# A change to a kernel

A Trainium2 kernel in raw Bass for eight cores. Each change is traced through the code before it is run; then its result is given, and at the end why.

## The inputs

From the reference program:

~~~python
kernel_name = 'mk_recurrent_d2_jaxref_r8_78a5b9'
~~~

The reference program's inputs, by name, type and shape, before any split over the cores:

~~~text
L0_attn_x: float32 [8, 512, 128]
L0_attn_in_proj_w: float32 [384, 128]
L0_attn_conv_w: float32 [256, 1, 4]
L0_attn_conv_b: float32 [256]
L0_attn_x_proj_w: float32 [128, 256]
L0_attn_dt_proj_w: float32 [256, 256]
L0_attn_dt_proj_b: float32 [256]
L0_attn_A_log: float32 [256, 64]
L0_attn_D: float32 [256]
L0_attn_out_proj_w: float32 [128, 256]
L0_ffn_in_proj_w: float32 [384, 128]
L0_ffn_in_proj_b: float32 [384]
L0_ffn_out_proj_w: float32 [128, 128]
L0_ffn_out_proj_b: float32 [128]
L0_ffn_ln1_g: float32 [128]
L0_ffn_ln1_b: float32 [128]
L0_ffn_ln2_g: float32 [128]
L0_ffn_ln2_b: float32 [128]
L0_ffn_w_group: float32 [128, 4]
L0_ffn_b_group: float32 [4]
L0_ffn_w_expert: float32 [4, 128, 2]
L0_ffn_b_expert: float32 [4, 2]
L0_ffn_w1: float32 [8, 128, 256]
L0_ffn_b1: float32 [8, 256]
L0_ffn_w2: float32 [8, 256, 128]
L0_ffn_b2: float32 [8, 128]
L1_attn_W_qkv: float32 [384, 128]
L1_attn_W_proj: float32 [128, 128]
L1_attn_b_proj: float32 [128]
L1_ffn_gate_w: float32 [15, 128]
L1_ffn_fc1_w: float32 [15, 256, 128]
L1_ffn_fc1_b: float32 [15, 256]
L1_ffn_geglu_mult: float32 [15, 128]
L1_ffn_fc2_w: float32 [15, 128, 128]
L1_ffn_fc2_b: float32 [15, 128]
L1_ffn_s_fc1_w: float32 [512, 128]
L1_ffn_s_fc1_b: float32 [512]
L1_ffn_s_geglu_mult: float32 [256]
L1_ffn_s_fc2_w: float32 [128, 256]
L1_ffn_s_fc2_b: float32 [128]
~~~

## The kernel

This version passes the check below. Parts that the changes do not touch are left out, as marked.

~~~python
from contextlib import ExitStack
from concourse import mybir
F32 = mybir.dt.float32
F32R = mybir.dt.float32r
ALU = mybir.AluOpType
ACT = mybir.ActivationFunctionType
AX = mybir.AxisListType.X
P = 128
CORES = 8
S = 512
T = S // P
H = 2
TH = T // H
SH = S // H
NH, HD = 16, 8
NG = NH // 4
DI = 256
E0, G0 = 8, 4
F0 = 256
E1, F1 = 15, 128
FS = 256
H1, HD1 = 4, 32
EPS = 1e-5
LN2 = 0.6931471805599453
SCALE = float(HD) ** -0.5
DECAY, GAIN = 0.9, 0.1
KS = 3 * HD
# ... lines 28 to 45 stand in the diff
           "gexp": 10, "expert": 11, "eexp": 12, "comb": 13, "cturn": 17, "cT": 18, "bias": 19}
POST_SLOTS = [1.5, 1.0]
POST0 = [ITEMS * (NG - 1) + OUTPUT + 3, ITEMS * (NI - 1) + OUTPUT + 3]
TAIL_AT = {"stats2": 0, "z2": 2, "gain": 3, "tanh": 4, "w": 5, "ws": 6, "stats3": 7, "xn1": 9, "turn4": 10, "xT1": 10,
           "logits1": 12, "lsub": 11, "lexp": 14}
GATE1_AT = {"lsum": 12, "score": 15, "top8": 17, "rep": 18, "mask": 18, "tsum": 19, "comb": 21, "cturn1": 23, "cT1": 23,
            "bias1": 27}
SPLIT1 = [ATT_END - 8 + 2 * i for i in range(1 + (E1 + 1) // 2)]
TAIL_SLOTS = [1.0, 1.5]
DOWN0 = 3
TAIL0 = [MOE0[0][-1] + 4, MOE0[1][-1] + 4]
GATE1 = [TAIL0[0] - 1, TAIL0[1] + 14]
RING, DOWN, ADD = 3, 5, 6
# ... lines 59 to 64 left out
class Uses:
    def __init__(self, made, read, names):
        self.made, self.read = made, read
        self.at = {n: i for i, n in enumerate(names)}
    def start(self, name):
        return self.at[name]
    def full(self, name):
        return self.at[name] + 1
class Steps:
    def __init__(self, sem, names):
        self.sem = sem
# ... lines 76 to 88 stand in the diff
        at.append((GATE1[h] + GATE1_AT["cturn1"], f"cT1_{h}"))
# ... lines 90 to 95 stand in the diff
V = {}
for _name, _width in VEC:
    V[_name] = sum(w for n, w in VEC[:len(V)])
NVEC = sum(w for _, w in VEC)
ROWS = ["ln1_g", "ln1_b", "ln2_g", "ln2_b", "gate_b", "bo", "bp", "sb"]
# ... lines 101 to 103 left out
TAIL = ["stats2", "moments2", "eps2", "rstd2", "z2", "gain", "bias", "tanh", "half", "w", "ws", "x_new",
        "stats3", "moments3", "eps3", "rstd3", "xn1"]
GATE1_STEPS = ["lmax", "lexp", "lsum", "lrec", "score", "top8", "top3", "rep", "mask", "tw", "tsum", "tsum_eps", "trec", "comb"]
FIN = ["gated", "w", "out"]
CONSTS = ["pad", "mhalf", "v_zero", "v_ones", "up", "bv_wide", "decay", "ebase", "lg", "m8v", "lv"]
SETUP = ["dt_half", "w_out0"]
def build(nc, d, out):
    with ExitStack() as ctx:
        def sb(name, shape, dt=F32):
            return ctx.enter_context(nc.sbuf_tensor(name, shape, dt))
        def sem(name):
            return ctx.enter_context(nc.semaphore(name))
        def flat(ap):
            return ap.rearrange("p a n -> p (a n)")
        w_k = sb("w_k", [P, NG, P])
        w_q = sb("w_q", [P, NG, P])
        w_v = sb("w_v", [P, P])
        w_in0 = sb("w_in0", [P, DI + P])
# ... lines 122 to 133 left out
        sfc2 = sb("sfc2", [P, 2, P])
# ... lines 135 to 148 left out
        xT = sb("xT", [P, S])
# ... lines 150 to 152 left out
        stack_a = sb("stack_a", [P, 2, S], F32R)
        qs = sb("qs", [P, NG, S], F32R)
        ks = sb("ks", [P, NG, S], F32R)
        qm = sb("qm", [P, 2, 4, SH], F32R)
        qx = sb("qx", [P, 2, 4, SH], F32R)
        v_aug = sb("v_aug", [P, T, NH, 32])
        nm = sb("nm", [P, 2, TH, 4])
        pad = sb("pad", [P, TH, P])
        probs = sb("probs", [P, 8, S])
# ... lines 162 to 165 left out
        up = sb("up", [P, 2, S + 3])
# ... lines 167 to 174 left out
        z1 = sb("z1", [P, TH, P])
# ... lines 176 to 211 left out
        bank = [ctx.enter_context(nc.psum_tensor(f"bank{i}", [P, S], F32)) for i in range(8)]
        ps_m, ps_t = bank[0:2], bank[2:4]
        ps_o, ps_a, ps_b, ps_c = bank[4:8]
        ps_g = bank[2:5]
        ps_y = bank[0:2]
# ... lines 217 to 220 left out
        w_in, w_val = sem("w_in"), sem("w_val")
# ... lines 222 to 224 left out
        w_lin1 = sem("w_lin1")
        w_ffn1 = sem("w_ffn1")
        ga = Uses(sem("ga_made"), sem("ga_read"), GA_USES)
        gb = Uses(sem("gb_made"), sem("gb_read"), GB_USES)
        gc = Uses(sem("gc_made"), sem("gc_read"), gc_uses())
# ... lines 230 to 239 stand in the diff
        s_made, s_read = sem("s_made"), sem("s_read")
        pieces = sem("pieces")
        t_made, exp_done = sem("t_made"), sem("exp_done")
        pv_done, ot_made = sem("pv_done"), sem("ot_made")
        rden_done = sem("rden_done")
# ... lines 245 to 249 left out
        z_made, z_sb, y_made, y_read = (sem(n) for n in ("z_made", "z_sb", "y_made", "y_read"))
# ... lines 251 to 255 left out
        scaled1 = sem("scaled1")
        out_sem = sem("out_sem")
        def col(name, i=0, n=P):
            return vec[0:n, V[name] + i:V[name] + i + 1]
        def wide(name, n):
            return vec[:, V[name]:V[name] + n]
# ... lines 262 to 286 left out
        def fc1_pair(i):
            return flat(fc1[:, 2 * i:min(2 * i + 2, E1), :])
        def fc1_pair_hi(i):
            t = (qs, ks)[i // NG]
            return t[:, i % NG, 0:2 * F1 * min(2, E1 - 2 * i)]
        def fc1_pair_lo(i):
            t = (qm, qx)[i // NG][:].rearrange("p a r n -> p (a r n)")
            lo = 4 * F1 * (i % NG)
            return t[:, lo:lo + 2 * F1 * min(2, E1 - 2 * i)]
        def unit_weights(u, i):
            if u < 2:
                lo = i * FS + u * P
                return stack_a[:, 0, lo:lo + P], stack_a[:, 1, lo:lo + P]
            e = u - 2
            lo = e % 2 * 2 * F1 + i * F1
            return fc1_pair_hi(e // 2)[:, lo:lo + F1], fc1_pair_lo(e // 2)[:, lo:lo + F1]
# ... lines 303 to 309 stand in the diff
        block = program.__enter__()
        @block.sync
        def _(sp):
            xr = d["x"].rearrange("b (t p) d -> b p t d", p=P)[0]
            sp.dma_start(half(x_all, 0), half(xr, 0)).then_inc(x_in[0], 16)
            sp.dma_start(w_k[:], d["w_k"]).then_inc(w_stack, 16)
            sp.dma_start(vec[:], d["vec"]).then_inc(w_vec, 16)
            sp.dma_start(w_in0[:], d["w_in0"]).then_inc(w_in, 16)
            sp.dma_start(w_v[:], d["w_v"]).then_inc(w_val, 16)
            for dst, name in ((w_o0, "w_o0"), (w_gate0, "w_gate0"), (b2, "b2"), (fb2, "fc2_b")):
                sp.dma_start(dst[:], d[name]).then_inc(w_early, 16)
            sp.dma_start(rows[:], d["rows"].partition_broadcast(P)).then_inc(w_early, 16)
            for dst, name in ((w_dt, "w_dt"), (w_out0, "w_out0")):
                sp.dma_start(dst[:], d[name]).then_inc(w_ssm, 16)
            for dst, name in ((w1, "w1"), (w2, "w2")):
                sp.dma_start(dst[:], d[name]).then_inc(w_moe0, 16)
            for dst, name in ((w_qkv1, "w_qkv1"), (w_proj1, "w_proj1"), (w_gate1, "w_gate1"), (block1, "block1")):
                sp.dma_start(dst[:], d[name]).then_inc(w_lin1, 16)
            for dst, name in ((sfc1, "sfc1"), (sfc2, "sfc2"), (fc1, "fc1"), (fc2, "fc2")):
                sp.dma_start(dst[:], d[name]).then_inc(w_ffn1, 16)
# ... lines 330 to 334 left out
        @block.tensor
        def _(pe):
            def turn(dst, src, n):
                for t in range(n):
                    mm = pe.transpose(dst[:, t * P:(t + 1) * P], src[:, t * P:(t + 1) * P], ident[:])
# ... lines 340 to 362 stand in the diff
                turn(ps_c, flat(pad), TH).then_inc(gc.made, 1)
            def scores(j):
                n, kt, rp = j // ITEMS, j % ITEMS // 2, j % 2
# ... lines 366 to 376 stand in the diff
                pe.wait_ge(exp_done, ITEMS * n + 2 * kt + 2)
                if n == 0 and kt == 0:
                    pe.wait_ge(v_read, 1)
                if n >= 1 and kt == 0:
                    pe.wait_ge(ot_made, n)
                for r in range(4):
                    mm = pe.matmul(ps_o[32 * r:32 * r + 32, 0:SH], v_aug[:, kt, 4 * g + r, :],
                                   probs[:, 2 * kt + r // 2, r % 2 * SH:(r % 2 + 1) * SH], start=(kt == 0), stop=(kt == T - 1))
                mm.then_inc(pv_done, 1)
            def ssm_at(s):
                for i in range(2):
                    if s == AT[f"z{i}"]:
# ... lines 389 to 394 stand in the diff
                        pe.matmul(ps_a[:], w_dt[:, 1, i * P:(i + 1) * P], uc[:, 1, :], start=False, stop=True).then_inc(ga.made, 1)
                if s == AT["p"]:
                    pe.wait_ge(ssm_gu, 2)
                    pe.wait_ge(setup.sem, setup.after("w_out0"))
                    pe.wait_ge(ga.read, ga.start("p"))
                    pe.matmul(ps_a[:], w_out0[:, 0, :], gu[:, 0, :], start=True, stop=False)
                if s == AT["p"] + SECOND:
                    pe.matmul(ps_a[:], w_out0[:, 1, :], gu[:, 1, :], start=False, stop=True).then_inc(ga.made, 1)
                if s == AT["res"]:
                    pe.wait_ge(ga.read, ga.start("res"))
                    pe.matmul(ps_a[:], w_in0[:, DI:DI + P], xT[:], start=True, stop=True).then_inc(ga.made, 1)
                if s == AT["s_turn"]:
                    pe.wait_ge(ga.read, ga.full("res"))
                    turn(ps_a, sT, T).then_inc(ga.made, 1)
            def post_at(h, p):
                c, ps = post[h], ps_b
# ... lines 411 to 416 stand in the diff
                    for t in range(TH):
                        mm = pe.matmul(ps[:, t * P:(t + 1) * P], o_nT[:, t * P:(t + 1) * P], w_o0[:], start=True, stop=True)
                    mm.then_inc(gb.made, 1)
                if p == POST_AT["turn2"]:
                    pe.wait_ge(c.sem, c.after("z"))
                    pe.wait_ge(gb.read, gb.start(f"turn2_{h}"))
                    turn(ps, flat(z1), TH).then_inc(gb.made, 1)
                if p == POST_AT["logits"]:
                    pe.wait_ge(gb.read, gb.start(f"logits_{h}"))
                    n = G0 + E0
                    for t in range(TH):
                        mm = pe.matmul(ps[:, n * t:n * (t + 1)], x1T[:, h, t * P:(t + 1) * P], w_gate0[:], start=True, stop=True)
                    mm.then_inc(gb.made, 1)
                if p == POST_AT["cturn"]:
                    pe.wait_ge(c.sem, c.after("second"))
                    pe.wait_ge(gb.read, gb.start(f"cturn_{h}"))
                    for t in range(TH):
                        mm = pe.transpose(ps[0:E0, t * P:(t + 1) * P], comb[:, h, t].rearrange("p g e -> p (g e)"), ident[:])
                    mm.then_inc(gb.made, 1)
                if p == POST_AT["bias"]:
                    pe.wait_ge(gb.read, gb.start(f"bias_{h}"))
                    for t in range(TH):
                        mm = pe.matmul(ps[:, t * P:(t + 1) * P], cT[:, h, t * P:(t + 1) * P], b2[:], start=True, stop=True)
                    mm.then_inc(gb.made, 1)
            def expert_up(h, e):
                k = h * E0 + e
                if e == 0:
# ... lines 444 to 455 stand in the diff
                mm.then_inc(z_made, 1)
            def expert_down(h, e):
                k = h * E0 + e
                pe.wait_ge(z_sb, 2 * (k + 1))
                if k == 0:
                    pe.wait_ge(s_read, ITEMS * NI)
                if k >= 2:
                    pe.wait_ge(y_read, k - 1)
                for t in range(TH):
                    for c in range(2):
                        mm = pe.matmul(ps_y[k % 2][:, t * P:(t + 1) * P], hz[:, k % 2, c, t * P:(t + 1) * P], w2[:, e, c, :],
                                       start=(c == 0), stop=(c == 1))
                mm.then_inc(y_made, 1)
# ... lines 469 to 473 left out
            def tail_at(h, p):
# ... lines 475 to 479 left out
                if p == TAIL_AT["logits1"]:
# ... lines 481 to 483 left out
                    for t in range(TH):
                        mm = pe.matmul(ps_a[:, E1 * t:E1 * (t + 1)], xT1[:, h, t * P:(t + 1) * P], w_gate1[:], start=True, stop=True)
                    mm.then_inc(ga.made, 1)
            def gate1_at(h, p):
                if p == GATE1_AT["cturn1"]:
                    pe.wait_ge(gate1[h].sem, gate1[h].after("comb"))
                    pe.wait_ge(gc.read, gc.start(f"cT1_{h}"))
                    for t in range(TH):
                        mm = pe.transpose(ps_c[0:E1, t * P:(t + 1) * P], comb1[:, TH * h + t, :], ident[:])
                    mm.then_inc(gc.made, 1)
                if p == GATE1_AT["bias1"]:
                    pe.wait_ge(gc.read, gc.start(f"bias1_{h}"))
                    for t in range(TH):
                        mm = pe.matmul(ps_c[:, t * P:(t + 1) * P], cT1[:, h, t * P:(t + 1) * P], fb2[:], start=True, stop=True)
                    mm.then_inc(gc.made, 1)
            def lin_at(h, p):
# ... lines 500 to 502 left out
                if p == LIN_AT["kv"]:
                    pe.wait_ge(gb.read, gb.start(f"lkv_{h}"))
                    for t in range(TH):
                        mm = pe.matmul(ps_b[:, 2 * P * t:2 * P * (t + 1)], xT1[:, h, t * P:(t + 1) * P], w_qkv1[:, P:3 * P],
                                       start=True, stop=True)
                    mm.then_inc(gb.made, 1)
            def lin_end_at(p):
                if p == LIN2_AT["vk"]:
                    pe.wait_ge(gb.read, gb.start("vk"))
                    pe.wait_ge(consts.sem, consts.after("lv"))
                    for t in range(T):
                        mm = pe.matmul(ps_b[:, 0:P + 1], lk[:, t, :], lv[:, t, 0:P + 1], start=(t == 0), stop=(t == T - 1))
                    mm.then_inc(gb.made, 1)
                for h in range(H):
                    if p == LIN2_AT["num"] + 2 * h:
                        pe.wait_ge(gb.read, gb.start(f"num_{h}"))
                        for t in range(TH):
                            n = P + H1
                            tt = TH * h + t
                            mm = pe.matmul(ps_b[:, n * t:n * (t + 1)], lqT[:, tt * P:(tt + 1) * P], kvx[:], start=True, stop=True)
# ... lines 523 to 527 left out
                    if p == LIN2_AT["pr"] + 2 * h:
                        pe.wait_ge(gc.read, gc.full(f"loT_{h}"))
                        pe.wait_ge(gb.read, gb.start(f"pr_{h}"))
                        for t in range(TH):
                            tt = TH * h + t
                            mm = pe.matmul(ps_b[:, t * P:(t + 1) * P], l_oT[:, tt * P:(tt + 1) * P], w_proj1[:], start=True, stop=True)
                        mm.then_inc(gb.made, 1)
            def unit_up(h, u):
# ... lines 536 to 550 left out
                for i, at in ((1, 0), (0, SH)):
# ... lines 552 to 555 left out
                    mm = pe.matmul(o, lo, xh, start=False, stop=True)
                mm.then_inc(gx_made, 1)
            def unit_down(h, u):
# ... lines 559 to 565 left out
                for t in range(TH):
                    mm = pe.matmul(ps_y[k % 2][:, t * P:(t + 1) * P], a1[:, k % RING, t * P:(t + 1) * P], w, start=True, stop=True)
                mm.then_inc(y1_made, 1)
# ... lines 569 to 573 left out
            pe.wait_ge(consts.sem, consts.after("pad"))
            for i in range(WARM[0]):
                warm()
            pe.wait_ge(w_ident, 16)
            for h in range(H):
                pe.wait_ge(pre[h].sem, pre[h].after("xn"))
                pe.wait_ge(ga.read, ga.start(f"xT_{h}"))
                turn(ps_a, flat(half(xn, h)), TH).then_inc(ga.made, 1)
                for i in range(WARM[h + 1]):
# ... lines 583 to 597 stand in the diff
                if s < ITEMS * NI:
                    maxima(s)
                for n in range(NI):
                    for kt in range(T):
                        if s == ITEMS * n + WEIGHTED[kt]:
                            weighted(n, kt)
# ... lines 604 to 615 stand in the diff
                        shift(n)
                    if s == ITEMS * n + OUTPUT + 1:
                        pe.wait_ge(ot_made, n + 1)
                        pe.wait_ge(gc.read, gc.start(f"ot{n}"))
                        turn(ps_c, oT[:], TH).then_inc(gc.made, 1)
# ... lines 621 to 627 left out
                lin_end_at(s - LIN_END)
                ffn1(s)
        @block.scalar
        def _(act):
            a = nc.scalar
# ... lines 633 to 649 stand in the diff
                        act.wait_ge(ga.made, ga.full(f"z{i}"))
                        if i == 0:
# ... lines 652 to 663 stand in the diff
                        a.activation(tap[:, k % 2, :], up[:, i, j:j + S], ACT.Identity,
                                     scale=col("conv_w", 4 * i + j)).then_inc(conv_tap, 1)
                if s == AT["s_turn"] + 1:
                    act.wait_ge(ga.made, ga.full("s_turn"))
                    a.copy(flat(s_tok), ps_a[:]).then_inc(ga.read, 1)
            def post_at(h, p):
                c = post[h]
                if p == POST_AT["on_sb"]:
                    act.wait_ge(gb.made, gb.full(f"onT_{h}"))
                    a.copy(o_nT[:], ps_b[:, 0:SH]).then_inc(gb.read, 1)
                if p == POST_AT["x1"]:
                    act.wait_ge(gb.made, gb.full(f"turn2_{h}"))
                    a.activation(x1T[:, h, :], ps_b[:, 0:SH], ACT.Identity, bias=col("ln1_b"), scale=col("ln1_g")).then_inc(gb.read, 1)
# ... lines 677 to 685 left out
            def expert(h, e):
# ... lines 687 to 690 left out
                for c in range(2):
                    a.activation(hz[:, k % 2, c, :], ps_z(k)[:, SH * c:SH * (c + 1)], ACT.Relu,
                                 bias=col("b1", 2 * e + c)).then_inc(z_sb, 1)
# ... lines 694 to 696 left out
                    act.wait_ge(c.sem, c.after("bias"))
# ... lines 698 to 721 left out
            def unit(h, u):
# ... lines 723 to 726 left out
                bias = col("sfc1_b", 2 + u) if u < 2 else col("fc1_b", 2 * expert_of(u) + 1)
                a.activation(gel[:, k % RING, :], ps_g[k % RING][:, 0:SH], ACT.Gelu, bias=bias).then_inc(gelu_done, 1)
            def fin_at(h, p):
                if p == FIN_AT["tanh"]:
                    act.wait_ge(y1_read, UNITS * (h + 1))
                    if h == 1:
                        act.wait_ge(fin[0].sem, fin[0].after("w"))
                    a.activation(fth[:], half(acc1, h), ACT.Tanh, scale=0.5).then_inc(fin_th, 1)
            for h in range(H):
# ... lines 736 to 760 stand in the diff
                        act.wait_ge(pv_done, T * (n + 1))
                        if n >= 1:
                            act.wait_ge(gc.made, gc.full(f"ot{n - 1}"))
                        a.copy(oT[:], ps_o[:, 0:SH]).then_inc(ot_made, 1)
                for h in range(H):
                    post_at(h, post_step(h, s))
                if s == SPLIT1[0]:
                    act.wait_ge(ga.read, ga.full("k3"))
                    act.wait_ge(gb.read, gb.full("q3"))
                    act.wait_ge(w_ffn1, 16 * 4)
                    a.copy(stack_a[:, 0, :], sfc1[:]).then_inc(fc1_hi, 1)
                if s in SPLIT1[1:]:
                    i = SPLIT1.index(s) - 1
                    act.wait_ge(t_made, ITEMS * NI)
# ... lines 775 to 787 left out
        def _(dve):
            v = nc.vector
            def stats(src, i, lo, n, chain, names):
                for t in range(n):
                    ins = v.bn_stats(st6[:, i, lo + t], src[:, t])
                ins.then_inc(chain.sem, 1)
                dve.wait_ge(chain.sem, chain.after(names[0]))
                for t in range(n):
                    ins = v.bn_aggr(mv[:, i, lo + t], st6[:, i, lo + t])
                ins.then_inc(chain.sem, 1)
            def normal(dst, src, i, lo, n):
                for t in range(n):
# ... lines 800 to 813 stand in the diff
                dve.wait_ge(s_made, ITEMS * (n + 1))
                q = qs[:, g, SH * h:SH * (h + 1)]
                v.tensor_tensor(q, q.bitcast(F32), ps_c[:, 0:SH], ALU.add).then_inc(gc.read, 1)
            def ssm_at(s):
                for i in range(2):
                    if s == AT[f"z{i}"] + SECOND + 2:
                        dve.wait_ge(ga.read, ga.full(f"z{i}"))
                        dve.wait_ge(conv_add, 6)
                        v.scalar_tensor_tensor(out=gu[:, i, :], in0=th[:, i, :], scalar=3.0, in1=uc[:, i, :], op0=ALU.add,
                                               op1=ALU.mult).then_inc(ssm_gu, 1)
                if s == AT["p"] + SECOND + 1:
                    dve.wait_ge(ga.made, ga.full("p"))
                    dve.wait_ge(consts.sem, consts.after("decay"))
                    v.tensor_tensor_scan(scan[:], decay[:], ps_a[:], 0.0, ALU.mult, ALU.add).then_inc(ga.read, 1)
# ... lines 828 to 830 left out
            def outputs(n):
# ... lines 832 to 836 left out
                dst = half(o_n, h)[:, :, 32 * g:32 * (g + 1)].rearrange("p t (r d) -> p t r d", r=4)
# ... lines 838 to 892 left out
            def add_expert(h, e):
# ... lines 894 to 902 left out
                for t in range(TH):
                    sums = acc0[:, TH * h + t]
                    ins = v.scalar_tensor_tensor(out=sums, in0=ps_y[k % 2][:, t * P:(t + 1) * P],
# ... lines 906 to 949 left out
            def gate1_at(h, p):
# ... lines 951 to 966 left out
                if p == GATE1_AT["top8"]:
                    dve.wait_ge(c.sem, c.after("score"))
                    for t in range(TH):
                        ins = v.max(m8[:, t], lg[:, 2, t])
                    step("top8", ins)
                    v.tensor_copy(m8v[:, :, 0:3], m8[:, :, 0:3]).then_inc(c.sem, 1)
                if p == GATE1_AT["rep"]:
                    dve.wait_ge(c.sem, c.after("top3"))
                    for t in range(TH):
                        ins = v.match_replace(lg[:, 3, t], m8v[:, t], lg[:, 2, t], -2.0)
# ... lines 977 to 979 left out
                    step("mask", v.tensor_tensor(ex(4), ex(3), ex(2), ALU.not_equal))
# ... lines 981 to 1014 left out
            def unit(h, u):
# ... lines 1016 to 1020 left out
                bias = col("sfc1_b", u) if u < 2 else col("fc1_b", 2 * expert_of(u))
                v.scalar_tensor_tensor(out=a1[:, k % RING, :], in0=ps_g[k % RING][:, SH:S], scalar=bias, in1=gel[:, k % RING, :],
                                       op0=ALU.add, op1=ALU.mult).then_inc(a1_done, 1)
            def add_unit(h, u):
# ... lines 1025 to 1035 left out
                for t in range(TH):
                    sums = acc1[:, TH * h + t]
                    ins = v.scalar_tensor_tensor(out=sums, in0=ps_y[k % 2][:, t * P:(t + 1) * P],
# ... lines 1039 to 1041 left out
            def fin_at(h, p):
                c = fin[h]
                if p == FIN_AT["tanh"]:
                    dve.wait_ge(gb.read, gb.full(f"pr_{h}"))
                    dve.wait_ge(y1_read, UNITS * (h + 1))
                    v.tensor_tensor(fv[:], half(acc1, h), half(s1, h), ALU.mult).then_inc(c.sem, 1)
                if p == FIN_AT["gate"]:
                    dve.wait_ge(c.sem, c.after("gated"))
                    dve.wait_ge(fin_th, h + 1)
                    v.scalar_tensor_tensor(out=fw[:], in0=fth[:], scalar=1.0, in1=fv[:], op0=ALU.add, op1=ALU.mult).then_inc(c.sem, 1)
                    dve.wait_ge(c.sem, c.after("w"))
                    v.scalar_tensor_tensor(out=half(x_all, h), in0=fw[:], scalar=0.5, in1=half(x_all, h), op0=ALU.mult,
                                           op1=ALU.add).then_inc(c.sem, 1)
            for h in range(H):
                dve.wait_ge(x_in[h], 16)
                stats(half(x_all, h), 0, TH * h, TH, pre[h], ["stats"])
            for h in range(H):
# ... lines 1059 to 1074 stand in the diff
                    if s == ITEMS * n + OUTPUT + 2:
                        outputs(n)
                if s == AT["bo"] + 1:
                    dve.wait_ge(gc.made, gc.full("bo"))
                    v.tensor_tensor(bo_all[:], rows[:, ROWS.index("bo"), :], ps_c[:, 0:P], ALU.add).then_inc(gc.read, 1)
                if s == AT["tables"]:
                    dve.wait_ge(w_ssm, 16 * 2)
                    dve.wait_ge(w_early, 16 * 5)
                    v.tensor_scalar(vec[:, V["dt_half"]:V["dt_half"] + 2], vec[:, V["dt_b"]:V["dt_b"] + 2], -LN2, 0.5, ALU.add,
                                    ALU.mult).then_inc(setup.sem, 1)
                    v.tensor_scalar(w_out0[:], w_out0[:], 0.25 * GAIN, None, ALU.mult).then_inc(setup.sem, 1)
# ... lines 1086 to 1110 left out
        def _(pool):
            p = nc.gpsimd
            def rsqrt(i, lo, n, chain, names):
                pool.wait_ge(chain.sem, chain.after(names[0]))
                p.tensor_scalar(rstd[:, i, 0, lo:lo + n], mv[:, i, lo:lo + n, 1], EPS, None, ALU.add).then_inc(chain.sem, 1)
                pool.wait_ge(chain.sem, chain.after(names[1]))
                p.tensor_tensor(rstd[:, i, 1, lo:lo + n], rstd[:, i, 0, lo:lo + n], mhalf[:, 0:n], ALU.pow).then_inc(chain.sem, 1)
            p.memset(pad[:], 0.0).then_inc(consts.sem, 1)
            p.memset(mhalf[:], -0.5).then_inc(consts.sem, 1)
            p.memset(v_aug[:], 0.0).then_inc(consts.sem, 1)
            pool.wait_ge(consts.sem, consts.after("v_zero"))
            p.memset(v_aug[:, :, :, HD:HD + 1], 1.0).then_inc(consts.sem, 1)
            p.memset(up[:, :, 0:3], 0.0).then_inc(consts.sem, 1)
            pool.wait_ge(consts.sem, consts.after("mhalf"))
            for h in range(H):
                rsqrt(0, TH * h, TH, pre[h], ["moments", "eps"])
            pool.wait_ge(w_vec, 16)
            p.tensor_copy(bv_wide[:], col("bv").broadcast_to([P, P])).then_inc(consts.sem, 1)
# ... lines 1129 to 1135 stand in the diff
                p.tensor_tensor(qm[:, n % 2], q, wide("strip1", H1).unsqueeze(2).broadcast_to([P, 4, SH]),
                                ALU.mult).then_inc(qm_made, 1)
            def shift_pieces(n):
                pool.wait_ge(s_read, ITEMS * (n + 1))
                if n >= 1:
                    pool.wait_ge(gc.made, gc.full(f"shift{n - 1}"))
                else:
                    pool.wait_ge(consts.sem, consts.after("pad"))
                at = strips(pad[:])
                p.tensor_copy(at[:, :, :, KS].bitcast(F32R), nm[:, n % 2]).then_inc(pieces, 1)
                pool.wait_ge(pieces, 2 * n + 1)
                p.tensor_tensor(at[:, :, :, KS + 1], nm[:, n % 2], at[:, :, :, KS], ALU.subtract).then_inc(pieces, 1)
            def shifted(n):
                h, g = n // NG, n % NG
                pool.wait_ge(gc.read, gc.full(f"shift{n}"))
                if n >= 2:
                    pool.wait_ge(t_made, ITEMS * (n - 1))
                q = qs[:, g, SH * h:SH * (h + 1)].bitcast(F32).unsqueeze(1).broadcast_to([P, 2, SH])
                for rp in range(2):
                    one = vec[:, V["strip1"] + 2 * rp:V["strip1"] + 2 * rp + 2]
                    p.tensor_tensor(qx[:, n % 2, 2 * rp:2 * rp + 2, :], q, one.unsqueeze(2).broadcast_to([P, 2, SH]),
                                    ALU.mult).then_inc(qx_made, 1)
            def scale_down(lo, hi):
                p.tensor_tensor(fc2[:, lo:hi], fc2[:, lo:hi], vec[:, V["mult"] + lo:V["mult"] + hi].unsqueeze(2).broadcast_to([P, hi - lo, P]),
                                ALU.mult).then_inc(scaled1, 1)
            def conv_sum(k):
                i = k // 3
                pool.wait_ge(conv_first, 2)
                pool.wait_ge(conv_tap, k + 1)
                if k:
# ... lines 1166 to 1186 stand in the diff
            p.tensor_tensor(xnb[:], xn[:], bo_all[:].unsqueeze(1).broadcast_to([P, T, P]), ALU.add).then_inc(xnb_made, 1)
            p.memset(decay[:], DECAY).then_inc(consts.sem, 1)
            p.memset(ebase[:], 2.718281828459045).then_inc(consts.sem, 1)
# ... lines 1190 to 1208 stand in the diff
                pool.wait_ge(acc0_init, 2 * h + 1)
                p.tensor_tensor(half(acc0, h), half(acc0, h), row("ln1_b", TH), ALU.add).then_inc(acc0_init, 1)
            shift_pieces(6)
            rsqrt(1, 0, TH, post[0], ["moments1", "eps1"])
            shifted(6)
# ... lines 1214 to 1219 stand in the diff
            for h in range(H):
                rsqrt(2, TH * h, TH, tail[h], ["moments2", "eps2"])
                rsqrt(3, TH * h, TH, tail[h], ["moments3", "eps3"])
            pool.wait_ge(ga.read, ga.full("logits1_1"))
            p.tensor_tensor(lg[:, 1, :, 0:E1], ebase[:], lg[:, 0, :, 0:E1], ALU.pow).then_inc(gate1[1].sem, 1)
# ... lines 1225 to 1243 left out
        "bq": strips(bi[0:P], range(3)).T, "bk": strips(bi[P:2 * P], range(3), 2).T,
        "mbq": strips(bi[0:P], [lo_q]).T, "mbk": strips(bi[P:2 * P], [lo_k]).T,
# ... lines 1246 to 1274 left out
        "w_q": c(strips(wi[0:P], range(3)).transpose(2, 0, 1)),
        "w_k": c(strips(wi[P:2 * P], range(3)).transpose(2, 0, 1)),
# ... lines 1277 to 1309 left out
~~~

## The check

Each version is built for the chip and then run in the instruction-level simulator with its race detector on. The run must end, and the outputs must be finite and agree with the reference within bounds. A version can fail by a data race, a semaphore race, a deadlock, NaN or inf, wrong values, a read of memory that it has not written, or a refusal by the build. The simulator fills memory that was never written with NaN and refuses most reads of bytes that still belong to an earlier tile.

## Change 1, to the kernel above

~~~diff
--- before.py
+++ after.py
@@ -28,18 +28,17 @@
 NI = H * NG
 ITEMS = 8
 LAG = 16
-EARLY = 4
-WARM = [8, 1, 1]
+WARM = [6, 0, 1]
 ATT_END = ITEMS * NI + LAG + 6
-MOE0 = [[ATT_END + o for o in (-14, -12, -10, -5, -2, 0, 3, 6)],
+MOE0 = [[ATT_END + o for o in (-5, -3, -1, 1, 3, 5, 7, 9)],
         [ATT_END + o for o in (11, 13, 16, 17, 19, 20, 22, 25)]]
 UNITS = E1 + 2
 FFN1 = [MOE0[1][-1] + 2, MOE0[1][-1] + 2 + 2 * UNITS]
 END = FFN1[1] + 2 * UNITS + 16
-AT = {"k1": 0, "q1": 1, "bo": 3, "k2": 5, "q2": 7, "k3": 11, "q3": 15, "conv": 7, "tables": 22, "z0": 29, "z1": 36, "p": 44,
-      "res": 52, "s_turn": 58}
-TAP = 3
-SECOND = 4
+AT = {"k2": 3, "q2": 4, "v": 7, "u0": 9, "u1": 10, "conv": 11, "k3": 13, "q3": 15, "bo": 16, "tables": 22,
+      "z0": 65, "z1": 68, "p": 72, "res": 75, "s_turn": 77}
+TAPS = [12, 18, 26, 34, 42, 50]
+SECOND = 1
 SHIFT, OUTPUT = 10, LAG + 10
 WEIGHTED = [LAG + 5, LAG + 5, LAG + 9, LAG + 9]
 POST_AT = {"onT": 0, "on_sb": 1, "proj": 2, "r1": 2, "rstd1": 4, "z": 5, "turn2": 6, "x1": 7, "logits": 8, "group": 9,
@@ -76,13 +75,13 @@
         self.at = {n: i for i, n in enumerate(names)}
     def after(self, name):
         return self.at[name] + 1
-GA_USES = ["xT_0", "xT_1", "k0", "k1", "k2", "k3", "z0", "z1", "p", "res", "s_turn",
+GA_USES = ["xT_0", "xT_1", "k0", "k2", "u0", "k3", "z0", "z1", "p", "res", "s_turn",
            "turn4_0", "logits1_0", "turn4_1", "logits1_1"]
-GB_USES = ["q0", "q1", "q2", "q3",
+GB_USES = ["q0", "q2", "u1", "q3",
            "onT_0", "proj_0", "turn2_0", "logits_0", "cturn_0", "bias_0", "onT_1", "proj_1", "turn2_1", "logits_1", "cturn_1",
            "bias_1", "lq_0", "lkv_0", "lq_1", "lkv_1", "vk", "num_0", "num_1", "pr_0", "pr_1"]
 def gc_uses():
-    at = [(0, "bo")]
+    at = [(-1, "k1"), (AT["bo"], "bo")]
     for n in range(NI):
         at += [(ITEMS * n + SHIFT, f"shift{n}"), (ITEMS * n + OUTPUT + 1, f"ot{n}")]
     for h in range(H):
@@ -90,6 +89,16 @@
         at.append((LIN_END + LIN2_AT["oT"] + 2 * h, f"loT_{h}"))
         at.append((GATE1[h] + GATE1_AT["bias1"], f"bias1_{h}"))
     return [n for _, n in sorted(at)]
+def max_bank(i):
+    if i < 4:
+        return i % 2
+    if i < 12:
+        return (2, 3, 0, 1)[i % 4]
+    return (0, 1, 5)[i % 3]
+def score_bank(j):
+    return (2, 3, 6)[j % 3] if 6 <= j < 36 else (2, 3)[j % 2]
+def last_on(bank_of, b, end):
+    return max((i for i in range(end) if bank_of(i) == b), default=None)
 VEC = [("bq", NG), ("bk", NG), ("mbq", NG), ("mbk", NG), ("mq", 1), ("mk", 1), ("conv_w", 8), ("conv_b", 2), ("dt_b", 2),
        ("dt_half", 2), ("bv", 1), ("ln1_g", 1), ("ln1_b", 1), ("b1", 16), ("fc1_b", 30), ("mult", 15), ("sfc1_b", 4),
        ("s_mult", 2), ("strip1", H1)]
@@ -230,10 +239,10 @@
         consts = Steps(sem("consts"), CONSTS)
         setup = Steps(sem("setup"), SETUP)
         pre = [Steps(sem(f"pre{h}"), PRE) for h in range(H)]
-        u_made, u_read = sem("u_made"), sem("u_read")
         v_made, v_read = sem("v_made"), sem("v_read")
         conv_first, conv_tap, conv_add = sem("conv_first"), sem("conv_tap"), sem("conv_add")
         ssm_gu = sem("ssm_gu")
+        go = Uses(sem("go_made"), sem("go_read"), ["q1"])
         stack_hi = sem("stack_hi")
         xnb_made = sem("xnb_made")
         qm_made, qx_made = sem("qm_made"), sem("qx_made")
@@ -303,7 +312,12 @@
         def before_bias(h):
             return sum(MOE0[h][e] + DOWN0 < POST0[h] + int((POST_AT["bias"] + 1) * POST_SLOTS[h]) for e in range(E0))
         def ps_z(k):
-            return ps_a if k < EARLY else ps_t[k % 2]
+            return ps_t[k % 2]
+        def stack_at(k):
+            g = k // 2
+            if k % 2 == 0:
+                return (gc, "k1", ps_c) if g == 1 else (ga, f"k{g}", ps_a)
+            return (go, "q1", ps_o) if g == 1 else (gb, f"q{g}", ps_b)
         def expert_of(u):
             return u - 2
         program = nc.Block()
@@ -340,23 +354,28 @@
                 return mm
             def warm():
                 pe.matmul(ps_c[:, 0:SH], pad[:, 0, :], flat(pad), start=True, stop=True)
-            def stack(ps, uses, name, w, g):
+            def stack(k):
+                uses, name, ps = stack_at(k)
                 pe.wait_ge(uses.read, uses.start(name))
-                pe.matmul(ps[:], w[:, g, :], xT[:], start=True, stop=True).then_inc(uses.made, 1)
+                pe.matmul(ps[:], (w_k, w_q)[k % 2][:, k // 2, :], xT[:], start=True, stop=True).then_inc(uses.made, 1)
             def maxima(i):
                 n, t, r = i // ITEMS, i % ITEMS // 4, i % 4
                 h, g = n // NG, n % NG
                 if i % ITEMS == 0 and h == 0:
-                    pe.wait_ge(ga.read, ga.full(f"k{g}"))
-                    pe.wait_ge(gb.read, gb.full(f"q{g}"))
-                if i >= 2:
-                    pe.wait_ge(s_read, i - 1)
+                    for k in (2 * g, 2 * g + 1):
+                        uses, name, _ = stack_at(k)
+                        pe.wait_ge(uses.read, uses.full(name))
+                was = last_on(max_bank, max_bank(i), i)
+                if was is not None:
+                    pe.wait_ge(s_read, was + 1)
+                elif max_bank(i) == 5:
+                    pe.wait_ge(ga.read, ga.full("k3"))
                 if n == 0:
                     q, k = qs[32 * r:32 * r + KS, g, t * P:(t + 1) * P], ks[32 * r:32 * r + KS, g, :]
                 else:
                     pe.wait_ge(qm_made, n)
                     q, k = qm[:, n % 2, r, t * P:(t + 1) * P], ks[:, g, :]
-                pe.matmul(ps_m[i % 2][:], q, k, start=True, stop=True).then_inc(s_made, 1)
+                pe.matmul(bank[max_bank(i)][:], q, k, start=True, stop=True).then_inc(s_made, 1)
             def shift(n):
                 pe.wait_ge(pieces, 2 * n + 2)
                 pe.wait_ge(gc.read, gc.start(f"shift{n}"))
@@ -366,11 +385,15 @@
                 g = n % NG
                 if j % ITEMS < 2:
                     pe.wait_ge(qx_made, 2 * n + rp + 1)
-                if j == 0:
-                    pe.wait_ge(u_read, 2)
-                if j >= 2:
-                    pe.wait_ge(exp_done, j - 1)
-                pe.matmul(ps_t[j % 2][:], ks[:, g, kt * P:(kt + 1) * P], qx[:, n % 2, 2 * rp:2 * rp + 2, :],
+                b = score_bank(j)
+                was = last_on(score_bank, b, j)
+                if was is not None:
+                    pe.wait_ge(exp_done, was + 1)
+                elif b == 6:
+                    pe.wait_ge(gb.read, gb.full("q3"))
+                else:
+                    pe.wait_ge(s_read, last_on(max_bank, b, ITEMS * NI) + 1)
+                pe.matmul(bank[b][:], ks[:, g, kt * P:(kt + 1) * P], qx[:, n % 2, 2 * rp:2 * rp + 2, :],
                           start=True, stop=True).then_inc(t_made, 1)
             def weighted(n, kt):
                 g = n % NG
@@ -389,6 +412,7 @@
                         if i == 0:
                             pe.wait_ge(conv_add, 6)
                             pe.wait_ge(w_ssm, 16 * 2)
+                            pe.wait_ge(s_read, ITEMS * NI)
                         pe.wait_ge(ga.read, ga.start(f"z{i}"))
                         pe.matmul(ps_a[:], w_dt[:, 0, i * P:(i + 1) * P], uc[:, 0, :], start=True, stop=False)
                     if s == AT[f"z{i}"] + SECOND:
@@ -411,6 +435,8 @@
                 if p == POST_AT["onT"]:
                     pe.wait_ge(gc.read, gc.full(f"ot{NG * h + NG - 1}"))
                     pe.wait_ge(gb.read, gb.start(f"onT_{h}"))
+                    if h == 0:
+                        pe.wait_ge(exp_done, last_on(score_bank, 6, ITEMS * NI) + 1)
                     turn(ps, flat(half(o_n, h)), TH).then_inc(gb.made, 1)
                 if p == POST_AT["proj"]:
                     pe.wait_ge(gb.read, gb.start(f"proj_{h}"))
@@ -444,12 +470,8 @@
                     pe.wait_ge(gb.read, gb.full(f"turn2_{h}"))
                 if k == 0:
                     pe.wait_ge(w_moe0, 16 * 2)
-                    pe.wait_ge(ga.read, ga.full("s_turn"))
-                if k == EARLY:
                     pe.wait_ge(exp_done, ITEMS * NI)
-                if 1 <= k < EARLY:
-                    pe.wait_ge(z_sb, 2 * k)
-                if k >= EARLY + 2:
+                if k >= 2:
                     pe.wait_ge(z_sb, 2 * (k - 1))
                 for c in range(2):
                     mm = pe.matmul(ps_z(k)[:, SH * c:SH * (c + 1)], w1[:, e, c * P:(c + 1) * P], x1T[:, h, :], start=True, stop=True)
@@ -583,15 +605,8 @@
                     warm()
             pe.wait_ge(w_stack, 16 * 2)
             pe.wait_ge(ga.read, ga.full("xT_1"))
-            stack(ps_a, ga, "k0", w_k, 0)
-            stack(ps_b, gb, "q0", w_q, 0)
-            pe.wait_ge(w_in, 16)
-            for i in range(2):
-                pe.matmul(ps_t[i][:], w_in0[:, i * P:(i + 1) * P], xT[:], start=True, stop=True).then_inc(u_made, 1)
-            pe.wait_ge(w_val, 16)
-            for t in range(T):
-                mm = pe.matmul(ps_o[:, t * P:(t + 1) * P], xT[:, t * P:(t + 1) * P], w_v[:], start=True, stop=True)
-            mm.then_inc(v_made, 1)
+            for k in range(4):
+                stack(k)
             for s in range(END):
                 if 0 <= s - LAG < ITEMS * NI:
                     scores(s - LAG)
@@ -604,12 +619,23 @@
                 if s == AT["bo"]:
                     pe.wait_ge(w_early, 16 * 5)
                     pe.wait_ge(consts.sem, consts.after("bv_wide"))
+                    pe.wait_ge(gc.read, gc.start("bo"))
                     pe.matmul(ps_c[:, 0:P], bv_wide[:], w_o0[:], start=True, stop=True).then_inc(gc.made, 1)
-                for g in range(1, NG):
-                    if s == AT[f"k{g}"]:
-                        stack(ps_a, ga, f"k{g}", w_k, g)
-                    if s == AT[f"q{g}"]:
-                        stack(ps_b, gb, f"q{g}", w_q, g)
+                for k in range(4, 2 * NG):
+                    at = AT["kq"[k % 2] + str(k // 2)]
+                    if s == at:
+                        stack(k)
+                for i, (uses, ps) in enumerate(((ga, ps_a), (gb, ps_b))):
+                    if s == AT[f"u{i}"]:
+                        pe.wait_ge(w_in, 16)
+                        pe.wait_ge(uses.read, uses.start(f"u{i}"))
+                        pe.matmul(ps[:], w_in0[:, i * P:(i + 1) * P], xT[:], start=True, stop=True).then_inc(uses.made, 1)
+                if s == AT["v"]:
+                    pe.wait_ge(w_val, 16)
+                    pe.wait_ge(go.read, go.full("q1"))
+                    for t in range(T):
+                        mm = pe.matmul(ps_o[:, t * P:(t + 1) * P], xT[:, t * P:(t + 1) * P], w_v[:], start=True, stop=True)
+                    mm.then_inc(v_made, 1)
                 ssm_at(s)
                 for n in range(NI):
                     if s == ITEMS * n + SHIFT:
@@ -633,17 +659,20 @@
             act.dma_start(half(x_all, 1), half(d["x"].rearrange("b (t p) d -> b p t d", p=P)[0], 1)).then_inc(x_in[1], 16)
             act.dma_start(ident[:], d["ident"]).then_inc(w_ident, 16)
             act.dma_start(w_q[:], d["w_q"]).then_inc(w_stack, 16)
-            def stack(uses, name, ps, k, mask, bias):
+            def stack(k):
+                uses, name, ps = stack_at(k)
                 act.wait_ge(uses.made, uses.full(name))
                 if k >= 2:
-                    act.wait_ge(*((ga.read, ga.full(f"k{k // 2 - 1}")) if k % 2 == 0 else (gb.read, gb.full(f"q{k // 2 - 1}"))))
-                a.activation(stack_a[:, k % 2, :], ps[:], ACT.Identity, bias=bias, scale=mask).then_inc(stack_hi, 1)
+                    was, name, _ = stack_at(k - 2)
+                    act.wait_ge(was.read, was.full(name))
+                mask, bias = (("mk", "mbk"), ("mq", "mbq"))[k % 2]
+                a.activation(stack_a[:, k % 2, :], ps[:], ACT.Identity, bias=col(bias, k // 2), scale=col(mask)).then_inc(stack_hi, 1)
             def exps(j):
                 n = j // ITEMS
                 act.wait_ge(t_made, j + 1)
                 if n >= 1:
                     act.wait_ge(pv_done, T * (n - 1) + j % ITEMS // 2 + 1)
-                a.activation(probs[:, j % ITEMS, :], ps_t[j % 2][:], ACT.Exp, scale=SCALE).then_inc(exp_done, 1)
+                a.activation(probs[:, j % ITEMS, :], bank[score_bank(j)][:], ACT.Exp, scale=SCALE).then_inc(exp_done, 1)
             def ssm_at(s):
                 for i in range(2):
                     if s == AT[f"z{i}"] + SECOND + 1:
@@ -652,12 +681,13 @@
                             act.wait_ge(setup.sem, setup.after("dt_half"))
                         a.activation(th[:, i, :], ps_a[:], ACT.Tanh, bias=col("dt_half", i), scale=0.5).then_inc(ga.read, 1)
                 if s == AT["conv"]:
-                    act.wait_ge(u_read, 2)
+                    act.wait_ge(ga.read, ga.full("u0"))
+                    act.wait_ge(gb.read, gb.full("u1"))
                     for i in range(2):
                         a.activation(uc[:, i, :], up[:, i, 0:S], ACT.Identity, bias=col("conv_b", i),
                                      scale=col("conv_w", 4 * i)).then_inc(conv_first, 1)
                 for k in range(6):
-                    if s == AT["conv"] + 2 + TAP * k:
+                    if s == TAPS[k]:
                         i, j = k // 3, k % 3 + 1
                         if k >= 2:
                             act.wait_ge(conv_add, k - 1)
@@ -736,25 +766,27 @@
                 act.wait_ge(ga.made, ga.full(f"xT_{h}"))
                 a.copy(xT[:, SH * h:SH * (h + 1)], ps_a[:, 0:SH]).then_inc(ga.read, 1)
             act.wait_ge(w_vec, 16)
-            stack(ga, "k0", ps_a, 0, col("mk"), col("mbk", 0))
-            stack(gb, "q0", ps_b, 1, col("mq"), col("mbq", 0))
-            act.wait_ge(consts.sem, consts.after("up"))
-            for i in range(2):
-                act.wait_ge(u_made, i + 1)
-                a.copy(up[:, i, 3:3 + S], ps_t[i][:]).then_inc(u_read, 1)
-            act.wait_ge(v_made, 1)
-            act.wait_ge(consts.sem, consts.after("v_ones"))
-            for t in range(T):
-                ins = a.copy(v_aug[:, t, :, 0:HD], ps_o[:, t * P:(t + 1) * P].rearrange("p (h d) -> p h d", d=HD))
-            ins.then_inc(v_read, 1)
+            for k in range(4):
+                stack(k)
             for s in range(END):
                 if 0 <= s - LAG < ITEMS * NI:
                     exps(s - LAG)
-                for g in range(1, NG):
-                    if s == AT[f"k{g}"] + 1:
-                        stack(ga, f"k{g}", ps_a, 2 * g, col("mk"), col("mbk", g))
-                    if s == AT[f"q{g}"] + 1:
-                        stack(gb, f"q{g}", ps_b, 2 * g + 1, col("mq"), col("mbq", g))
+                for k in range(4, 2 * NG):
+                    at = AT["kq"[k % 2] + str(k // 2)]
+                    if s == at + 1:
+                        stack(k)
+                for i, (uses, ps) in enumerate(((ga, ps_a), (gb, ps_b))):
+                    if s == AT[f"u{i}"] + 1:
+                        if i == 0:
+                            act.wait_ge(consts.sem, consts.after("up"))
+                        act.wait_ge(uses.made, uses.full(f"u{i}"))
+                        a.copy(up[:, i, 3:3 + S], ps[:]).then_inc(uses.read, 1)
+                if s == AT["v"] + 1:
+                    act.wait_ge(v_made, 1)
+                    act.wait_ge(consts.sem, consts.after("v_ones"))
+                    for t in range(T):
+                        ins = a.copy(v_aug[:, t, :, 0:HD], ps_o[:, t * P:(t + 1) * P].rearrange("p (h d) -> p h d", d=HD))
+                    ins.then_inc(v_read, 1)
                 ssm_at(s)
                 for n in range(NI):
                     if s == ITEMS * n + OUTPUT:
@@ -800,14 +832,16 @@
                     ins = v.tensor_scalar(dst[:, t], src[:, t], mv[:, i, lo + t, 0:1], rstd[:, i, 1, lo + t:lo + t + 1],
                                           ALU.subtract, ALU.mult)
                 return ins
-            def stack(uses, name, ps, k, dst, g, bias):
+            def stack(k):
+                uses, name, ps = stack_at(k)
+                g = k // 2
                 dve.wait_ge(stack_hi, k + 1)
-                v.scalar_tensor_tensor(out=dst[:, g, :], in0=ps[:], scalar=bias, in1=stack_a[:, k % 2, :].bitcast(F32),
-                                       op0=ALU.add, op1=ALU.subtract).then_inc(uses.read, 1)
+                v.scalar_tensor_tensor(out=(ks, qs)[k % 2][:, g, :], in0=ps[:], scalar=col(("bk", "bq")[k % 2], g),
+                                       in1=stack_a[:, k % 2, :].bitcast(F32), op0=ALU.add, op1=ALU.subtract).then_inc(uses.read, 1)
             def maximum(i):
                 n, t, r = i // ITEMS, i % ITEMS // 4, i % 4
                 dve.wait_ge(s_made, i + 1)
-                v.tensor_reduce(nm[:, n % 2, t, r:r + 1], ps_m[i % 2][:], AX, ALU.max, negate=True).then_inc(s_read, 1)
+                v.tensor_reduce(nm[:, n % 2, t, r:r + 1], bank[max_bank(i)][:], AX, ALU.max, negate=True).then_inc(s_read, 1)
             def shift_rows(n):
                 h, g = n // NG, n % NG
                 dve.wait_ge(gc.made, gc.full(f"shift{n}"))
@@ -1059,16 +1093,16 @@
                 dve.wait_ge(pre[h].sem, pre[h].after("rstd"))
                 normal(half(xn, h), half(x_all, h), 0, TH * h, TH).then_inc(pre[h].sem, 1)
             dve.wait_ge(w_vec, 16)
-            stack(ga, "k0", ps_a, 0, ks, 0, col("bk", 0))
-            stack(gb, "q0", ps_b, 1, qs, 0, col("bq", 0))
+            for k in range(2):
+                stack(k)
             for s in range(END):
                 if s < ITEMS * NI:
                     maximum(s)
-                for g in range(1, NG):
-                    if s == AT[f"k{g}"] + 2:
-                        stack(ga, f"k{g}", ps_a, 2 * g, ks, g, col("bk", g))
-                    if s == AT[f"q{g}"] + 2:
-                        stack(gb, f"q{g}", ps_b, 2 * g + 1, qs, g, col("bq", g))
+                if s < 2:
+                    stack(2 + s)
+                for k in range(4, 2 * NG):
+                    if s == AT["kq"[k % 2] + str(k // 2)] + 2:
+                        stack(k)
                 for n in range(NI):
                     if s == ITEMS * n + SHIFT:
                         shift_rows(n)
@@ -1129,7 +1163,8 @@
             def heads(n):
                 h, g = n // NG, n % NG
                 if n < NG:
-                    pool.wait_ge(gb.read, gb.full(f"q{g}"))
+                    uses, name, _ = stack_at(2 * g + 1)
+                    pool.wait_ge(uses.read, uses.full(name))
                 if n >= 2:
                     pool.wait_ge(s_made, ITEMS * (n - 1))
                 q = qs[:, g, SH * h:SH * (h + 1)].bitcast(F32).unsqueeze(1).broadcast_to([P, 4, SH])
@@ -1166,21 +1201,11 @@
                     pool.wait_ge(conv_add, k)
                 p.tensor_tensor(uc[:, i, :], uc[:, i, :], tap[:, k % 2, :], ALU.add).then_inc(conv_add, 1)
             heads(1)
-            shift_pieces(0)
-            conv_sum(0)
-            heads(2)
-            shifted(0)
-            conv_sum(1)
-            conv_sum(2)
-            shift_pieces(1)
-            heads(3)
-            shifted(1)
-            conv_sum(3)
-            conv_sum(4)
-            shift_pieces(2)
-            conv_sum(5)
-            heads(4)
-            shifted(2)
+            for n in range(4):
+                shift_pieces(n)
+                heads(n + 2)
+                shifted(n)
+                conv_sum(n)
             pool.wait_ge(gc.read, gc.full("bo"))
             for h in range(H):
                 pool.wait_ge(pre[h].sem, pre[h].after("xn"))
@@ -1190,19 +1215,11 @@
             p.memset(lg[:], -1.0).then_inc(consts.sem, 1)
             p.memset(m8v[:], -1.0).then_inc(consts.sem, 1)
             p.memset(lv[:, :, P:P + 4], 1.0).then_inc(consts.sem, 1)
-            shift_pieces(3)
-            heads(5)
-            shifted(3)
-            pool.wait_ge(w_ffn1, 16 * 4)
-            scale_down(0, E1 // 2)
-            shift_pieces(4)
-            heads(6)
-            shifted(4)
-            scale_down(E1 // 2, E1)
-            shift_pieces(5)
-            heads(7)
-            shifted(5)
-            p.tensor_tensor(sfc2[:], sfc2[:], wide("s_mult", 2).unsqueeze(2).broadcast_to([P, 2, P]), ALU.mult).then_inc(scaled1, 1)
+            for n in range(4, 6):
+                shift_pieces(n)
+                heads(n + 2)
+                shifted(n)
+                conv_sum(n)
             def residual(h):
                 pool.wait_ge(post[h].sem, post[h].after("z"))
                 p.tensor_tensor(half(acc0, h), z1[:], row("ln1_g", TH), ALU.mult).then_inc(acc0_init, 1)
@@ -1214,6 +1231,10 @@
             residual(0)
             shift_pieces(7)
             shifted(7)
+            pool.wait_ge(w_ffn1, 16 * 4)
+            scale_down(0, E1 // 2)
+            scale_down(E1 // 2, E1)
+            p.tensor_tensor(sfc2[:], sfc2[:], wide("s_mult", 2).unsqueeze(2).broadcast_to([P, 2, P]), ALU.mult).then_inc(scaled1, 1)
             rsqrt(1, TH, TH, post[1], ["moments1", "eps1"])
             residual(1)
             pool.wait_ge(consts.sem, consts.after("m8v"))
~~~

### Trace

1. The hunks in order.
 - Constants: `WARM`, `MOE0[0]`, `AT`, `TAPS`, `SECOND`; `EARLY` and `TAP` go.
 - Use lists: GA becomes xT_0, xT_1, k0, k2, u0, k3, z0...; GB becomes q0, q2, u1, q3, ...; gc gains k1 at -1 and bo at 16.
 - New `max_bank`, `score_bank`, `last_on`: banks 0, 1, 2, 3, 5 for maxima and 2, 3, 6 for scores.
 - `u_made`/`u_read` go; `go` is added for q1 in bank 4.
 - `ps_z` uses banks 2, 3 only; new `stack_at`.
 - TensorE: `stack`, `maxima`, `scores` get bank functions and new waits; z0 waits `s_read`; onT_0 waits `exp_done`; `expert_up` waits change.
 - TensorE prologue: four stacks; u and v move into the loop with k2, q2, k3, q3.
 - ScalarE: `stack`, `exps`, conv, taps, prologue and loop likewise.
 - VectorE: `stack`, `maximum`; stacks 0, 1 before the loop, 2, 3 at s = 0, 1, the others at AT + 2.
 - GpSimd: `heads` takes its wait from `stack_at`; conv sums and fc2 scaling are reordered.

2. Use counters. ga: xT_0 is 0, xT_1 is 1, k0 is 2, k2 is 3, u0 is 4, k3 is 5, so `ga.full("k3")` is 6. gb: q0 is 0, q2 is 1, u1 is 2, q3 is 3. gc: sorted gives k1 (-1), shift0 (10), bo (16), shift1 (18). Program order: k2 at s=3, u0 at 9, k3 at 13 on ga; q2 at 4, u1 at 10, q3 at 15 on gb. The lists agree with the order of issue.

3. Prologue. `for k in range(4): stack(k)` on TensorE writes k0 to bank 5, q0 to bank 6, k1 to bank 7, q1 to bank 4. Could the k1 write clash with the warm matmuls, also in bank 7? Both are TensorE writes, and the Trainium skill (TensorE) states that matmuls start and complete in program order. ScalarE stack(2) overwrites `stack_a[:, 0]` only after `was.read` full for k0, which VectorE increments after reading that half. Stack(3) does the same with q0. These close.

4. First trips of the maxima. i=0..3 use banks 0, 1, 0, 1; i=2 waits `s_read` >= 1 and i=3 waits >= 2. i=4 and 5 go to banks 2 and 3 with no wait; nothing printed wrote these banks earlier, since u no longer uses them. i=6 has bank 0, last used at 2: wait 3. i=7: bank 1, wait 4. i=8: bank 2, wait 5. i=11: bank 1, wait 8. i=12: bank 0 (last 10), wait 11. i=13: bank 1 (last 11), wait 12. VectorE is a strict FIFO and each `maximum(i)` increments `s_read` once, so these counts name the right reads.

5. Does item 8 get k1 and q1? It waits `uses.read` full for k=2, 3: gc.read 1 and go.read 1. VectorE runs `if s < 2: stack(2 + s)` at s=0 and 1, after `maximum(0)` and `maximum(1)`, which need only items 0 and 1. `qm_made` 1 comes from `heads(1)`, which waits for q1 and is not behind later maxima. It closes.

6. u and v. v at s=7 waits `go.read` full, already met. u0 at s=9 waits ga.start("u0") = 4: xT_0, xT_1, k0 and k2, the last read by VectorE at s=5 after `maximum(5)`. u1 at s=10 waits gb 2: q2, read by VectorE at s=6. ScalarE copies u0 at s=10, making ga.read 5. TensorE's k3 at s=13, after `maxima(13)`, waits ga.start("k3") = 5: met. `shift(0)` at s=10 needs pieces 2, which GpSimd makes from eight `s_read` counts; VectorE has read items 0 to 7 by then. No block appears up to k3's matmul.

7. Item 14. `max_bank(14)` is `(0, 1, 5)[14 % 3]` = 5, the first use of bank 5 by a maximum, so `was` is None and the branch is `elif max_bank(i) == 5: pe.wait_ge(ga.read, ga.full("k3"))`, a wait for 6. Who supplies the sixth increment? k3's matmul was issued at s=13. ScalarE at s=14 runs stack(6), raising `stack_hi` to 7, but ScalarE's stack does not increment ga.read. The increment is on VectorE's `scalar_tensor_tensor(...).then_inc(uses.read, 1)`, issued where `s == AT["k3"] + 2`, that is s=15.

8. Can VectorE reach s=15? Its loop body begins with `if s < ITEMS * NI: maximum(s)`. At s=14 it executes `dve.wait_ge(s_made, i + 1)` with 15. `s_made` rises by one per `maxima`, and TensorE has issued items 0 to 13, so it stands at 14. The fifteenth increment is on the matmul of item 14, which sits behind the wait of step 7. VectorE therefore holds at s=14, before stack(6).

9. Is there a way out? Another ga.read increment before k3 would have to come from a use already made; xT_0, xT_1, k0, k2 and u0 give exactly 5, and the next use after k3 is z0 at s=65. TensorE cannot go past its wait in the queue: its reordering, by the Trainium skill (TensorE), pulls only LDWEIGHTS ahead, and MATMULs stay in program order. VectorE is strict FIFO. So TensorE waits for ga.read 6 (now 5), VectorE waits for `s_made` 15 (now 14), and each is the other's only supplier.

10. Do the other engines change it? ScalarE next needs t_made at s=16 for `exps(0)`, which comes from TensorE after item 15. GpSimd's `shift_pieces(1)` needs `s_read` 16. Both stop behind the same cycle. Would an error arise earlier? Steps 3 to 6 closed the bank reuses up to item 13: bank 4 passes from q1 to v behind go.read, and bank 5 passes k0, k2, u0, k3 behind ga.read.

11. Remaining places, briefly. `scores(0)` waits `s_read` 9, as bank 2's last maximum is item 8: sound. Bank 6 scores start at j=8 (s=24) behind q3's read, which VectorE would do at s=17: sound. onT_0 waits for `exp_done` 36, j=35 being the last on bank 6: sound. None of these is reached.

12. Weighing. The cycle between TensorE at item 14 and VectorE at item 14 depends on no timing: k3 is read one step after the maximum that waits for that read. It is met on every schedule, before any score is computed. No earlier fault was found. The forecast is a run that stops with TensorE and VectorE waiting on each other.

Verdict before the run: it deadlocks (chance of passing: 2 in 100).

### Result

The version deadlocked.

~~~text
DeadlockException: Deadlock detected!
simulate(): machine quiescent with 14 timeline(s) still parked — deadlock:
  Core 0: PE waits for ACT, ACT waits for PE.
  Core 0: PE is stuck at I-165 (EventSemaphore, just before kernel.py:378): ga_read (Sem113) is 5 and must be >= 6. ACT I-1610 (Activation, kernel.py:682) would add 1, but comes 117 instructions after I-1428, where ACT is stuck; 9 more instructions would add to it.
  Core 0: ACT is stuck at I-1428 (Activation, kernel.py:675): t_made (Sem137) is 0 and must be >= 1. PE I-174 (Matmult, kernel.py:396) would add 1, but comes 6 instru
~~~

## Trying a fix

Steps 7 to 9 found this: PE's `ga_read` wait at 5 of 6 is item 14's wait for k3. ACT's `t_made` wait at 0 is `exps(0)`, held behind it. VectorE must read k3 before `maximum(14)`; moving k3 to s=11 keeps the bank plan.

~~~diff
--- before.py
+++ after.py
@@ -36,5 +36,5 @@
 FFN1 = [MOE0[1][-1] + 2, MOE0[1][-1] + 2 + 2 * UNITS]
 END = FFN1[1] + 2 * UNITS + 16
-AT = {"k2": 3, "q2": 4, "v": 7, "u0": 9, "u1": 10, "conv": 11, "k3": 13, "q3": 15, "bo": 16, "tables": 22,
+AT = {"k2": 3, "q2": 4, "v": 7, "u0": 9, "u1": 10, "conv": 11, "k3": 11, "q3": 15, "bo": 16, "tables": 22,
       "z0": 65, "z1": 68, "p": 72, "res": 75, "s_turn": 77}
 TAPS = [12, 18, 26, 34, 42, 50]
~~~

TensorE issues k3 at s=11 after ScalarE's u0 copy at s=10; ScalarE splits it at 12 and VectorE reads it at 13, after `maximum(13)`. Item 14 then finds `ga_read` 6. The order of the ga uses and their counts stay. The risk is a second fault later in the run, hidden by the deadlock, for instance in left-out code that depends on the moved expert slots. The printed waits for later scores, conv sums and z0 close. Chance of passing: 77 in 100.

The patched version passed the check.

The run confirms that `"k3": 11` ends the deadlock and that no second fault shows; nothing was run on a chip. The patch cures the fault and keeps the bank plan. It gives up slack: k3 follows the u0 copy by one step, and the first conv tap now stands behind `stack(6)` on ScalarE. "VectorE must read k3 before `maximum(14)`" holds only while item 14 has bank 5. The printed lines show no other place to mend.

## Why change 1 failed

Each wait blocks its engine's own stream, so a count must not come from an instruction that stands behind the work it releases. That rule comes from the code. The Trainium skill on TensorE says that MATMULs keep program order and that VectorE is strict FIFO, so a chip would hang too. Before the change the maxima used only `ps_m`, banks 0 and 1, and waited for no stack read of their own step.

The trace in hindsight. The forecast of a deadlock was right, and steps 7 and 8 decided it. The message bears out the 5 of step 9 and ScalarE's stop in step 10. The ScalarE increment of `ga_read` that it names comes behind `exps(0)`, for a use after k3, so it is not the read of k3 that item 14 is meant to wait for. The printed part shows no VectorE wait, so the pair named in step 9 rests on the code, which settles it. Step 1 is loose in saying that gc gains bo, which was already listed at 0 and moves to 16. The orders accepted for items 0 to 13 are consistent with TensorE having reached item 14. The places in step 11 were not reached in that run; the patched version keeps those lines and ran through them without a report.

To carry over. When a PSUM bank is handed to a new use in a per-step schedule, compare the step at which the old contents are read with the step of the first new write. If the reading engine must first consume the result of that new write, or of anything that the writing engine issues after it, the wait can never be met.
